# A change to a kernel

A Trainium2 kernel in raw Bass. Each change is traced through the code before it is run; then its result is given, and at the end why.

## The inputs

From the reference program:

~~~python
kernel_name = 'mk_decoder_postln_d2_seqx_r8_7f5523'
~~~

The reference program's inputs, by name, type and shape:

~~~text
x: float32 [16, 256, 128]
ctx_768: float32 [16, 1601, 96]
L0_attn_qkv_w: float32 [384, 128]
L0_attn_out_w: float32 [128, 128]
L0_attn_out_b: float32 [128]
L0_xattn_w_q: float32 [128, 128]
L0_xattn_b_q: float32 [128]
L0_xattn_w_k: float32 [96, 128]
L0_xattn_b_k: float32 [128]
L0_xattn_w_v: float32 [96, 128]
L0_xattn_b_v: float32 [128]
L0_xattn_w_o: float32 [128, 128]
L0_xattn_b_o: float32 [128]
L0_ffn_gate_w: float32 [32, 128]
L0_ffn_e_bias: float32 [32]
L0_ffn_up_w: float32 [32, 64, 128]
L0_ffn_down_w: float32 [32, 128, 64]
L0_ffn_shared_up_w: float32 [256, 128]
L0_ffn_shared_down_w: float32 [128, 256]
L1_attn_A_log: float32 [128, 16]
L1_attn_B_mat: float32 [128, 16]
L1_attn_C_mat: float32 [128, 16]
L1_attn_D_vec: float32 [128]
L1_attn_W_dt: float32 [128, 128]
L1_attn_b_dt: float32 [128]
L1_xattn_Wq: float32 [128, 128]
L1_xattn_bq: float32 [128]
L1_xattn_Wkv: float32 [256, 96]
L1_xattn_bkv: float32 [256]
L1_xattn_Wo: float32 [128, 128]
L1_xattn_bo: float32 [128]
L1_ffn_W_fc: float32 [512, 128]
L1_ffn_b_fc: float32 [512]
L1_ffn_A_fc: float32 [16, 128]
L1_ffn_B_fc: float32 [512, 16]
L1_ffn_W_proj: float32 [128, 512]
L1_ffn_b_proj: float32 [128]
L1_ffn_A_proj: float32 [16, 512]
L1_ffn_B_proj: float32 [128, 16]
~~~

## The kernel

This version passes the check below. Parts that the changes do not touch are left out, as marked.

~~~python
from contextlib import ExitStack
import numpy as np
import concourse.bass as bass
from concourse import mybir
F32 = mybir.dt.float32
BF16 = mybir.dt.bfloat16
ALU = mybir.AluOpType
ACT = mybir.ActivationFunctionType
AX = mybir.AxisListType
P = 128
B, S, D = 16, 256, 128
H, DH = 16, 8
NKV, DC = 1601, 96
QT = S // P
NT = B * QT
EPS = 1e-5
SCALE = 1.0 / float(np.sqrt(np.float32(DH)))
PARTS = 3
STACK = PARTS * PARTS * DH
MROW = 96
KROWS = MROW + PARTS
TWO_ONES = 0x3F803F80
# ... lines 23 to 28 left out
class Attention:
    def __init__(self, name, keys):
        self.name = name
        self.keys = keys
        self.cross = keys != S
# ... lines 34 to 39 left out
        self.nb = H * self.units
# ... lines 41 to 46 left out
        if self.cross:
# ... lines 48 to 52 left out
            self.ksplit = [(s, min(256, keys - s)) for s in range(0, keys, 256)]
        else:
# ... lines 55 to 57 left out
            self.ksplit = [(0, keys)]
        self.prep = ["XT"] + (["CT0", "CT1"] if self.cross else []) + ["Q", "K0"] + (["K1"] if self.cross else [])
        self.values = ["V0", "V1"] if self.cross else ["V0"]
        self.reader = {"A": "dve", "XT": "act", "CT0": "dve", "CT1": "dve", "Q": "dve", "K0": "dve",
                       "K1": "dve", "V0": "dve", "V1": "dve", "ONT": "act", "OUT": "dve"}
        self.pro = self._prologue()
        self.plans = {"pro": self.pro, "first": self._iteration(False, True), "loop": self._iteration(True, True),
                      "last": self._iteration(True, False)}
        self.ring = {p: [e for slot in plan for e in slot if e[0] in self.reader]
                     for p, plan in self.plans.items()}
        self.n_pro = len(self.ring["pro"])
        self.n_first = len(self.ring["first"])
        self.n_loop = len(self.ring["loop"])
        assert self.n_loop % 2 == 0
    def _prologue(self):
        slots = [[(k, 0)] for k in self.prep[:-1] if k not in ("K0", "K1")]
        slots += [[("SPLIT_Q", 0)]]
        slots += [[(k, 0)] for k in self.prep if k in ("K0", "K1")]
        slots += [[("SPLIT_K", 0, j)] for j in range(len(self.ksplit))]
        slots += [[(k, 0)] for k in self.values]
        slots += [[("VX", h, 0)] for h in range(2)]
# ... lines 79 to 81 left out
    def _iteration(self, has_before, has_next):
        n, u = self.nb, self.units
# ... lines 84 to 86 left out
        if has_before:
            for step, at in self._end():
                slots[at].append((*step, -1))
# ... lines 90 to 92 left out
        for h in range(H - 2):
            slots[h * u + (4 if self.cross else 0)].append(("VX", h + 2, 0))
        if has_next:
            nxt = 1
            if self.cross:
                at = {"XT": 1, "CT0": u + 1, "CT1": 2 * u + 1, "Q": u + 5, "K0": 3 * u + 1, "K1": 4 * u + 3,
                      "V0": 13 * u + 3, "V1": 14 * u + 3}
                slots[3 * u + 2].append(("SPLIT_Q", nxt))
                for j in range(len(self.ksplit)):
                    slots[4 * u + 6 * j + 1].append(("SPLIT_K", nxt, j))
            else:
                at = {"XT": 0, "Q": 1, "K0": 2, "V0": 14}
                slots[2].append(("SPLIT_Q", nxt))
                slots[3].append(("SPLIT_K", nxt, 0))
            for k, s in at.items():
                slots[s].append((k, nxt))
            for h in range(2):
                slots[15 * u + 3 * h + 1 if self.cross else n - 1].append(("VX", h, 1))
        for h in range(H):
# ... lines 112 to 115 left out
            if has_next or hm < H:
                at = h * u + (5 if h in (0, H - 1) else 4) if self.cross else (4 if h == 3 else h)
                slots[at].append(("MT", hm % H, hm // H))
        for h in range(H):
            for j in range(self.pvs):
                at = h * u + min(2 * j + 1, u - 1) + 2
                if at < n:
                    slots[at].append(("PV", h, j, 0))
            if h % PAIR == PAIR - 1 and (h + 1) * u + 1 < n:
                slots[(h + 1) * u + 1].append(("EV", h, 0))
        if not has_next:
            for step, at in self._end():
                slots[n + at].append((*step, 0))
        assert has_next is False or not any(slots[n:])
        return slots if not has_next else slots[:n]
    def _end(self):
        n, u = self.nb, self.units
        steps = []
        for at in range(n, n + 4):
            steps += [(("FOLD", h), at - n) for h in range(1, H, PAIR) if (h + 1) * u + 3 == at]
            steps += [(("PV", h, j), at - n) for h in range(H) for j in range(self.pvs)
                      if h * u + min(2 * j + 1, u - 1) + 2 == at]
# ... lines 138 to 143 stand in the diff
        return {"pro": k, "first": self.n_pro + k}.get(
            part, self.n_pro + self.n_first + self.n_loop * (i - 1) + k)
    def released(self, part, k, i, who):
        count = lambda units: sum(self.reader[e[0]] == who for e in units)
        here = count(self.ring[part][:k])
        if part == "pro":
            return here
        if part == "first":
            return count(self.ring["pro"]) + here
        return count(self.ring["pro"]) + count(self.ring["first"]) + (i - 1) * count(self.ring["loop"]) + here
def attention(nc, top, cfg, X, ident_f, ident_b, ones_row, fold, ctx_dram, wts):
    n = cfg.name
    with ExitStack() as ctx:
        def sb(name, shape, dt):
            return ctx.enter_context(nc.sbuf_tensor(f"{n}_{name}", shape, dt))
        def pb(name, shape, dt):
            return ctx.enter_context(nc.psum_tensor(f"{n}_{name}", shape, dt))
        def sem(name):
            return top.enter_context(nc.semaphore(f"{n}_{name}"))
        NK, U, NB = cfg.keys, cfg.units, cfg.nb
        NKP = NK + NK % 2
        GROUPS, GH, GP = cfg.groups, cfg.gh, cfg.gp
        KD = DC + 1 if cfg.cross else D
# ... lines 167 to 170 left out
        bq = sb("bq", [D, 1], F32)
        bo = sb("bo", [1, D], F32)
# ... lines 173 to 175 left out
        xT = sb("xT", [D, S], F32)
        C = sb("C", [P, cfg.nch, DC], F32) if cfg.cross else None
        cT = sb("cT", [DC + 1, NK], F32) if cfg.cross else xT
        qf = sb("qf", [D, S], F32)
        kf = sb("kf", [D, NK], F32)
        res = sb("res", [D, 512], F32)
        qparts = sb("qparts", [D, PARTS, S], BF16)
        kparts = sb("kparts", [D, PARTS, NKP], BF16)
        Qs = [sb(f"Q{j}", [KROWS, H, S], BF16) for j in range(cfg.bufs)]
        Ks = [sb(f"K{j}", [KROWS, H, NKP], BF16) for j in range(cfg.bufs)]
# ... lines 186 to 190 left out
        mp = sb("mp", [P, cfg.keep, QT, PARTS + 1], BF16)
        Pr = sb("Pr", [P, cfg.npr, 2 * S], F32)
        OTs = sb("OTs", [32 * cfg.quads, 2, S], F32)
        rden = sb("rden", [P, QT * H], F32)
        On = sb("On", [P, QT, D], F32)
        OnT = sb("OnT", [D, S], F32)
# ... lines 197 to 202 left out
        one = sb("one", [P, 1], F32)
        seen = sb("seen", [P, 1], F32)
        ring = pb("ring", [P, 2, 1024], F32)
        sT = pb("sT", [P, 2, 512], F32)
        oT = pb("oT", [P, S], F32)
# ... lines 208 to 213 left out
        rows_set = sem("rows_set")
# ... lines 215 to 217 left out
        by = {"dve": sem("ring_dve"), "act": sem("ring_act")}
        split_q = sem("split_q")
        split_k = sem("split_k")
        stacked = [sem(f"stacked{g}") for g in range(GROUPS)]
# ... lines 222 to 236 left out
        tensors = dict(wq=wq, wk=wk, wv=wv, wo=wo, bq=bq, bo=bo, raw=raw, raw_k=raw_k)
        NPV = cfg.nw
        PV = cfg.pvs
        READY = wts.n_ready + (5 if cfg.cross else 3) + cfg.keep
        SQ = 4 * 1
        SK = 4 * len(cfg.ksplit)
        STK = 16 * 18
        NVE = len(cfg.values)
        def fill_wait(pe, part, k, i):
            if k >= 2:
                who = cfg.reader[cfg.ring[part][k - 2][0]]
                pe.wait_ge(by[who], cfg.released(part, k - 1, i, who))
            elif part != "pro":
                two = [cfg.reader[e[0]] for e in cfg.ring["pro" if part == "first" else "first"][-2:]]
                who = two[k]
                pe.wait_ge(by[who], cfg.released(part, 0, i, who) - (1 if k == 0 and two[1] == who else 0))
        def parts_of(eng, body):
            body("pro", cfg.plans["pro"], 0, 0)
            body("first", cfg.plans["first"], 0, 0)
            assert (B - 2) % cfg.bufs == 0
            with eng.Fori(0, (B - 2) // cfg.bufs) as j:
                for k in range(cfg.bufs):
                    body("loop", cfg.plans["loop"], cfg.bufs * j + k + 1, (k + 1) % cfg.bufs)
# ... lines 260 to 265 stand in the diff
            loads = wts.loads(tensors)
            for dst, src in loads:
                sp.dma_start(dst, src, allow_slow_non_contiguous=True).then_inc(w_loaded, 16)
            def load_x(b):
                src = X[:, QT * b:QT * (b + 1), :] if isinstance(b, int) else X[:, bass.ds(b * QT, QT), :]
                sp.dma_start(xs[:, :, :], src).then_inc(xs_ready, 16)
            def load_ctx(b):
                full = (NK // P) * P
                if isinstance(b, int):
                    src = ctx_dram[b:b + 1]
                else:
                    src = ctx_dram[bass.ds(b, 1)]
                sp.dma_start(C[:, 0:NK // P, :],
                             src[:, 0:full, :].rearrange("o (c p) f -> p (o c) f", p=P)).then_inc(ctx_in, 16)
                sp.dma_start(C[0:NK - full, NK // P, :],
                             src[:, full:NK, :].rearrange("o p f -> (o p) f")).then_inc(ctx_in, 16)
            def stack(g, buf=0):
                for parts, dst, side, w in ((qparts, Qs[buf], 0, S), (kparts, Ks[buf], 1, NK)):
                    for a in range(PARTS):
                        for b in range(PARTS):
                            r = (a * PARTS + b) * DH
                            sp.dma_start(dst[r:r + DH, g * GH:(g + 1) * GH, 0:w],
                                         parts[g * GP:(g + 1) * GP, a if side else b, 0:w])\
                              .then_inc(stacked[g], 16)
            load_x(0)
            if cfg.cross:
                load_ctx(0)
            sp.wait_ge(rows_set, 2 * cfg.bufs)
            sp.wait_ge(split_q, SQ)
            sp.wait_ge(split_k, SK)
            stack(0)
            load_x(1)
            if cfg.cross:
                load_ctx(1)
                stack(1)
            def body(i, buf, has_next):
                sp.wait_ge(split_k, SK * (i + 2))
                if has_next:
                    load_x(i + 2)
                    if cfg.cross:
                        load_ctx(i + 2)
                if cfg.cross:
# ... lines 308 to 315 left out
            if cfg.cross:
# ... lines 317 to 320 left out
                with sp.Fori(0, (B - 4) // 2) as j:
                    for k in range(2):
                        body(2 * j + k + 1, k % 2, True)
                body(B - 3, B % 2, True)
            body(B - 2, (B - 1) % cfg.bufs, False)
        @block.gpsimd
        def _(pool):
            pool.memset(half_neg[:, :], -0.5).then_inc(w_ready, 1)
            pool.memset(eps[:, :], EPS).then_inc(w_ready, 1)
            pool.memset(one[:, :], 1.0).then_inc(w_ready, 1)
            if cfg.cross:
                pool.memset(Vf[:, cfg.nch - 1, :, :], 0.0).then_inc(w_ready, 1)
            pool.memset(V32[:, :, :, :], 0.0).then_inc(v_zero, 1)
            pool.wait_ge(v_zero, 1)
            for k in range(cfg.keep):
# ... lines 336 to 351 stand in the diff
                    for e in slot:
                        ring_now = k_ring
# ... lines 354 to 379 stand in the diff
                            if nxt or part == "pro":
                                vn = max(m for m, x in enumerate(cfg.ring[part]) if x[0] in ("V0", "V1"))
                                pool.wait_ge(by["dve"], cfg.released(part, vn + 1, i, "dve"))
                            if part == "pro":
                                pool.wait_ge(w_ready, READY)
                            if part != "pro" and not (part == "first" and not nxt and h < cfg.keep):
                                pool.wait_ge(weighed, (gh - cfg.keep + 1) * PV)
                            pool.tensor_tensor(V32[:, h % cfg.keep, :, (h % 2) * VR:(h % 2) * VR + DH], Vf[:, :, h, :],
                                               one[:, :].unsqueeze(2).broadcast_to([P, cfg.nch, DH]), ALU.mult).then_inc(v_ready, 1)
                        if e[0] == "A" and e[2] == cfg.max_units - 1:
                            h = e[1]
                            gh = (i + e[3]) * H + h
                            sl = h % cfg.keep
                            ones = one[:, :].broadcast_to([P, QT])
                            if cfg.cross:
                                pool.wait_ge(max_done, gh + 1)
                            else:
                                pool.wait_ge(by["dve"], cfg.released(part, ring_now + 1, i, "dve"))
                            if not ((part == "pro" or part == "first" and not e[3]) and h < cfg.keep):
                                pool.wait_ge(max_turned, gh - cfg.keep + 1)
                            pool.tensor_tensor(mp[:, sl, :, 0], nm[:, sl, :], ones, ALU.mult).then_inc(max_split, 1)
                            pool.wait_ge(max_split, 4 * gh + 1)
                            pool.tensor_tensor(mres[:, sl, :], nm[:, sl, :], mp[:, sl, :, 0],
                                               ALU.subtract).then_inc(max_split, 1)
                            pool.wait_ge(max_split, 4 * gh + 2)
                            pool.tensor_tensor(mp[:, sl, :, 1], mres[:, sl, :], ones,
                                               ALU.mult).then_inc(max_split, 1)
                            pool.wait_ge(max_split, 4 * gh + 3)
                            pool.tensor_tensor(mp[:, sl, :, 2], mres[:, sl, :], mp[:, sl, :, 1],
                                               ALU.subtract).then_inc(max_split, 1)
# ... lines 410 to 418 left out
        def _(pe):
            wts.turn(pe, tensors, ring, w_loaded, w_turned, ident_f)
            pe.wait_ge(w_ready, READY)
            def body(part, plan, i, buf):
# ... lines 423 to 425 left out
                for slot in plan:
                    for e in slot:
                        op = e[0]
                        if op in cfg.reader:
                            fill_wait(pe, part, k, i)
                            R = ring[:, cfg.ring_slot(part, k), :]
                            k += 1
                        nb = i if part == "pro" else i + 1
                        if op == "XT":
                            pe.wait_ge(xs_ready, 16 * (nb + 1))
                            for t in range(QT):
                                mm = pe.transpose(R[:, t * P:(t + 1) * P], xs[:, t, :], ident_f[:, :])
                            mm.then_inc(filled, 1)
                        elif op in ("CT0", "CT1"):
                            if op == "CT0":
                                pe.wait_ge(ctx_in, 32 * (nb + 1))
                            lo, hi = (0, 8) if op == "CT0" else (8, cfg.nch)
                            for c in range(lo, hi):
                                r = rows(c)
                                mm = pe.transpose(R[0:DC, (c - lo) * P:(c - lo) * P + r], C[0:r, c, :],
                                                  ident_f[0:r, 0:r])
                            mm.then_inc(filled, 1)
                        elif op == "Q":
                            pe.wait_ge(by["act"], cfg.released(part, 1 + [x[0] for x in cfg.ring[part]].index("XT"),
                                                               i, "act"))
                            pe.matmul(R[:, 0:S], wq[:, :], xT[:, :], start=True, stop=True).then_inc(filled, 1)
                        elif op in ("K0", "K1"):
                            names = [x[0] for x in cfg.ring[part]]
                            if op == "K0" and cfg.cross:
                                pe.wait_ge(by["dve"], cfg.released(part, 1 + names.index("CT1"), i, "dve"))
                            lo, hi = (0, min(1024, NK)) if op == "K0" else (1024, NK)
# ... lines 457 to 468 left out
                        elif op == "A":
                            _, h, m, nxt = e
                            b = i + nxt
                            Q, K = Qs[(buf + nxt) % cfg.bufs], Ks[(buf + nxt) % cfg.bufs]
                            if m == 0 and h % GH == 0:
                                pe.wait_ge(stacked[h // GH], STK * (b + 1))
# ... lines 475 to 500 left out
                        elif op == "B":
                            Q, K = Qs[buf], Ks[buf]
# ... lines 503 to 512 left out
                        elif op == "PV":
# ... lines 514 to 521 left out
                            for c in range(2 * first, min(2 * end, cfg.nch)):
                                r = rows(c)
                                slot = (h * U + c // 2) % cfg.npr
                                alone = cfg.cross and c == cfg.nch - 1
                                for q, s, w in ([(q, q * S // 4, S // 4) for q in range(4)] if alone else
                                                [(c % 4, 0, S)]):
                                    mm = pe.matmul(oT[32 * q:32 * q + 32, s:s + w], V32[0:r, h % cfg.keep, c, :],
                                                   Pr[0:r, slot, (c % 2) * S + s:(c % 2) * S + s + w],
# ... lines 530 to 546 left out
                        elif op == "ONT":
                            pe.wait_ge(on_ready, i + e[1] + 1)
                            for t in range(QT):
                                mm = pe.transpose(R[:, t * P:(t + 1) * P], On[:, t, :], ident_f[:, :])
                            mm.then_inc(filled, 1)
                        elif op == "OUT":
                            pe.wait_ge(by["act"], cfg.released(part, k - 1, i, "act"))
                            for t in range(QT):
                                pe.matmul(R[:, t * D:(t + 1) * D], OnT[:, t * P:(t + 1) * P], wo[:, :],
                                          start=(t == 0), stop=False, skip_group_check=True)
                                mm = pe.matmul(R[:, t * D:(t + 1) * D], ones_row[:, :], bo[:, :],
# ... lines 558 to 561 left out
        def _(act):
            def body(part, plan, i, buf):
                k = 0
                for slot in plan:
                    for e in slot:
                        op = e[0]
                        if op in cfg.reader:
                            R = ring[:, cfg.ring_slot(part, k), :]
# ... lines 570 to 572 left out
                        if op == "XT":
                            act.activation(xT[:, :], R[:, 0:S], ACT.Copy).then_inc(by["act"], 1)
                        elif op == "MT":
# ... lines 576 to 578 left out
                            Q = Qs[(buf + nxt) % cfg.bufs]
                            if part == "pro":
                                act.wait_ge(rows_set, 3 * cfg.bufs)
                            act.activation(Q[MROW:KROWS, h, :], mrow[0:PARTS, :], ACT.Copy).then_inc(max_rows, 1)
                        elif op == "B":
# ... lines 584 to 594 left out
                            act.activation(Pr[0:r, g % cfg.npr, 0:nchunk * S], sT[0:r, g % 2, 0:nchunk * S],
# ... lines 596 to 598 left out
                            gh = (i + d) * H + h
                            act.wait_ge(weighed, (gh + 1) * PV)
                            gp = (i + d) * (H // PAIR) + h // PAIR
                            if h >= 2 * PAIR or part != "first":
                                act.wait_ge(folded, gp - 1)
                            act.activation(OTs[:, h // PAIR % 2, :], oT[0:32 * cfg.quads, :],
                                           ACT.Copy).then_inc(o_out, 1)
                        elif op == "ONT":
                            act.activation(OnT[:, :], R[:, 0:S], ACT.Copy).then_inc(by["act"], 1)
            parts_of(act, body)
        @block.vector
        def _(dve):
            wts.place(dve, tensors, ring,
# ... lines 612 to 624 stand in the diff
                    for e in slot:
                        op = e[0]
                        if op in cfg.reader:
                            R = ring[:, cfg.ring_slot(part, k), :]
                            if cfg.reader[op] == "dve":
# ... lines 630 to 637 stand in the diff
                        elif op in ("K0", "K1"):
                            if op == "K0" and part != "pro":
                                dve.wait_ge(split_k, SK * nb)
                            lo, hi = (0, min(1024, NK)) if op == "K0" else (1024, NK)
                            dve.tensor_copy(kf[:, lo:hi], R[:, 0:hi - lo]).then_inc(by["dve"], 1)
                        elif op == "Q":
                            if part != "pro":
                                dve.wait_ge(split_q, SQ * nb)
                            if part == "pro":
                                dve.wait_ge(w_ready, READY)
                            dve.tensor_scalar(qf[:, :], R[:, 0:S], bq[:, 0:1], SCALE, ALU.add, ALU.mult)\
                               .then_inc(by["dve"], 1)
                        elif op in ("V0", "V1"):
                            lo, hi = (0, min(8, cfg.nch)) if op == "V0" else (8, cfg.nch)
                            if part == "pro":
# ... lines 653 to 664 left out
                            last.then_inc(by["dve"], 1)
                        elif op == "A":
# ... lines 667 to 669 left out
                            if m == 0 and not ((part == "pro" or part == "first" and not nxt) and h < cfg.keep):
                                dve.wait_ge(max_split, 4 * (gh - cfg.keep + 1))
                            if cfg.cross:
                                t, half = m // 2, m % 2
                                dve.tensor_reduce(
                                    nm4[:, sl, t, half:half + 1],
                                    R.rearrange("p (j n) -> p j n", j=2)[:, :, 0:cfg.block],
                                    AX.XY, ALU.max, negate=True).then_inc(by["dve"], 1)
                                if m == cfg.max_units - 1:
                                    dve.wait_ge(by["dve"], cfg.released(part, k, i, "dve"))
                                    dve.tensor_tensor(nm[:, sl, :], nm4[:, sl, :, 0], nm4[:, sl, :, 1],
                                                      ALU.min).then_inc(max_done, 1)
                            else:
                                dve.tensor_reduce(
                                    nm[:, sl, :], R.rearrange("p (t n) -> p t n", t=2)[:, :, 0:NK],
                                    AX.X, ALU.max, negate=True).then_inc(by["dve"], 1)
                        elif op == "ON":
# ... lines 687 to 691 left out
                            dve.tensor_tensor(
                                On[:, :, :].rearrange("p t (h d) -> p (t h) d", d=DH),
                                om[:, :, :, 0:DH].rearrange("p t h d -> p (t h) d"),
                                rden[:, :].unsqueeze(2).broadcast_to([P, QT * H, DH]),
                                ALU.mult).then_inc(on_ready, 1)
                        elif op == "OUT":
                            b = i + e[1]
                            xb = X[:, 2 * b:2 * b + 2, :] if isinstance(b, int) else X[:, bass.ds(b * 2, 2), :]
                            dve.tensor_tensor(y[:, :, :], R[:, 0:QT * D].rearrange("p (t f) -> p t f", t=QT),
                                              xb, ALU.add).then_inc(by["dve"], 1)
                            dve.wait_ge(by["dve"], cfg.released(part, k, i, "dve"))
# ... lines 703 to 708 left out
                        elif op == "LN":
                            b = i + e[1]
                            dve.wait_ge(ln_pool, 2 * b + 2)
                            for t in range(QT):
                                xo = X[:, 2 * b + t, :] if isinstance(b, int) else X[:, bass.ds(b * 2 + t, 1), :]
                                dve.tensor_scalar(xo, y[:, t, :] if isinstance(b, int) else y[:, t:t + 1, :],
                                                  mv[:, t, 0:1], rstd[:, t:t + 1],
                                                  ALU.subtract, ALU.mult).then_inc(ln_dve, 1)
            parts_of(dve, body)
class SelfWeights:
# ... lines 719 to 721 left out
    def loads(self, t):
        return [(t["raw"][:, 0:3, :], self.qkv_w.rearrange("(j p) c -> p j c", p=P)),
                (t["raw"][:, 3, :], self.out_w),
                (t["bo"][:, :], self.out_b.rearrange("(o n) -> o n", o=1))]
# ... lines 726 to 730 left out
    def place(self, dve, t, ring, w_loaded, w_turned, w_ready):
        dve.wait_ge(w_turned, 1)
        for j, w in enumerate((t["wq"], t["wk"])):
            dve.tensor_copy(as_groups(w[:, :], 1), heads_to_groups(ring[:, 0, j * D:(j + 1) * D], 1)).then_inc(w_ready, 1)
        for j, w in ((2, t["wv"]), (3, t["wo"])):
            dve.tensor_copy(w[:, :], ring[:, 0, j * D:(j + 1) * D]).then_inc(w_ready, 1)
        dve.memset(t["bq"][:, :], 0.0).then_inc(w_ready, 1)
GROUPS = 2
class CrossWeightsIn:
    n_ready = 3
    def __init__(self, w_q, b_q, w_k, b_k, w_v, b_v, w_o, b_o):
        self.w_q, self.b_q, self.w_k, self.b_k = w_q, b_q, w_k, b_k
        self.w_v, self.b_v, self.w_o, self.b_o = w_v, b_v, w_o, b_o
    def loads(self, t):
        row = lambda v: v.rearrange("(o n) -> o n", o=1)
        return [(t["raw"][:, 0, :], self.w_q),
                (t["raw"][0:DC, 1, :], self.w_k), (t["raw"][DC:DC + 1, 1, :], row(self.b_k)),
                (t["raw"][0:DC, 2, :], self.w_v), (t["raw"][DC:DC + 1, 2, :], row(self.b_v)),
                (t["wo"][:, :], self.w_o), (t["bo"][:, :], row(self.b_o))] + bias_in_groups(t["bq"], self.b_q)
    def turn(self, pe, t, ring, w_loaded, w_turned, ident_f):
        pe.wait_ge(w_loaded, 16 * (7 + GROUPS))
    def place(self, dve, t, ring, w_loaded, w_turned, w_ready):
        dve.wait_ge(w_loaded, 16 * (7 + GROUPS))
        raw = t["raw"]
        dve.tensor_copy(as_groups(t["wq"][:, :], GROUPS), heads_to_groups(raw[:, 0, :], GROUPS)).then_inc(w_ready, 1)
        dve.tensor_copy(as_groups(t["wk"][:, :], GROUPS), heads_to_groups(raw[0:DC + 1, 1, :], GROUPS)).then_inc(w_ready, 1)
        dve.tensor_copy(t["wv"][:, :], raw[0:DC + 1, 2, :]).then_inc(w_ready, 1)
class CrossWeightsOut:
    n_ready = 4
    def __init__(self, Wq, bq, Wkv, bkv, Wo, bo):
        self.Wq, self.bq, self.Wkv, self.bkv, self.Wo, self.bo = Wq, bq, Wkv, bkv, Wo, bo
    def loads(self, t):
        return [(t["raw"][:, 0, :], self.Wq), (t["raw"][:, 1, :], self.Wo),
                (t["raw_k"][:, :, 0:DC], self.Wkv.rearrange("(j p) c -> p j c", p=P)),
                (t["raw_k"][:, :, DC], self.bkv.rearrange("(j p) -> p j", p=P)),
                (t["bo"][:, :], self.bo.rearrange("(o n) -> o n", o=1))] + bias_in_groups(t["bq"], self.bq)
    def turn(self, pe, t, ring, w_loaded, w_turned, ident_f):
        pe.wait_ge(w_loaded, 16 * (5 + GROUPS))
        for j in range(2):
            pe.transpose(ring[:, 0, j * D:(j + 1) * D], t["raw"][:, j, :], ident_f[:, :])
        for j in range(2):
            mm = pe.transpose(ring[0:DC + 1, 0, 512 + j * P:512 + (j + 1) * P], t["raw_k"][:, j, :], ident_f[:, :])
        mm.then_inc(w_turned, 1)
    def place(self, dve, t, ring, w_loaded, w_turned, w_ready):
        dve.wait_ge(w_turned, 1)
        dve.tensor_copy(as_groups(t["wq"][:, :], GROUPS), heads_to_groups(ring[:, 0, 0:D], GROUPS)).then_inc(w_ready, 1)
        dve.tensor_copy(t["wo"][:, :], ring[:, 0, D:2 * D]).then_inc(w_ready, 1)
        kv = ring[0:DC + 1, 0, 512:512 + 2 * D].rearrange("p (g l s d) -> p s g d l", g=GROUPS, s=2, d=DH)
        dve.tensor_copy(as_groups(t["wk"][:, :], GROUPS), kv[:, 0]).then_inc(w_ready, 1)
        v = ring[0:DC + 1, 0, 512:512 + 2 * D].rearrange("p (h s d) -> p s h d", h=H, s=2)
        dve.tensor_copy(t["wv"][:, :].rearrange("p (h d) -> p h d", h=H), v[:, 1]).then_inc(w_ready, 1)
# ... lines 782 to 784 left out
def constants(nc, ctx, x_dram, X, ident_f, ident_b, ones_row, fold):
    x_in = ctx.enter_context(nc.semaphore("x_in"))
    set_ = ctx.enter_context(nc.semaphore("constants_set"))
    block = nc.Block()
    with block:
# ... lines 790 to 799 left out
        def _(pool):
            pool.memset(ident_f[:, :], 0.0).then_inc(set_, 1)
            pool.memset(ident_b[:, :], 0.0).then_inc(set_, 1)
            pool.memset(ones_row[:, :], 1.0).then_inc(set_, 1)
# ... lines 804 to 812 left out
def store(nc, ctx, X, out):
    stored = ctx.enter_context(nc.semaphore("stored"))
    with nc.Block() as block:
        @block.sync
        def _(sp):
            sp.dma_start(out.rearrange("b (t p) f -> p (b t) f", p=P), X[:, :, :]).then_inc(stored, 16)
            sp.wait_ge(stored, 16)
T = B * S
# ... lines 821 to 829 left out
def experts(nc, top, X, ident_f, ident_b, a):
    NC = NE * MI // P
    NCH = NC + SI // P
    with ExitStack() as ctx:
        def sb(name, shape, dt):
            return ctx.enter_context(nc.sbuf_tensor(f"moe_{name}", shape, dt))
        def sem(name):
            return top.enter_context(nc.semaphore(f"moe_{name}"))
# ... lines 838 to 868 left out
        seen = sb("seen", [P, 1], F32)
# ... lines 870 to 894 left out
        def took(n, eng):
            if n >= 4:
                eng.wait_ge(took_act if n % 2 == 0 else took_dve, (n - 4) // 2 + 1)
        def half(eng, j, n):
            copy = (lambda o, s: eng.activation(o, s, ACT.Copy)) if n % 2 == 0 else eng.tensor_copy
            sm = took_act if n % 2 == 0 else took_dve
# ... lines 901 to 909 left out
            ins.then_inc(sm, 1)
# ... lines 911 to 923 left out
        def _(pool):
# ... lines 925 to 936 left out
            with pool.Fori(0, NBLK) as i:
                for m in range(NCH):
                    q = m % 3
                    if m < NC:
                        pool.wait_ge(scaled, i * NC + m + 1)
                        pool.tensor_tensor(hh[:, q, :], r[:, q, :], rc[:, q, :], ALU.mult).then_inc(hidden, 1)
                    else:
                        pool.wait_ge(relu, i * NCH + m + 1)
                        pool.tensor_tensor(hh[:, q, :], r[:, q, :], r[:, q, :], ALU.mult).then_inc(hidden, 1)
# ... lines 946 to 950 left out
        def _(pe):
            pe.wait_ge(loaded, 16 * 6)
            n = 0
            pe.transpose(bank[:, 0, 0:NE], raw_gate[:, :], ident_f[0:NE, 0:NE]).then_inc(turned, 1)
# ... lines 955 to 983 left out
            pe.wait_ge(consts, 3 + PARTS * P // MI)
# ... lines 985 to 1126 left out
def layernorm(dve, y, X, i, stats, mv, rstd, ln_dve, at, ln_pool, pool_at, seen):
    dve.wait_ge(ln_dve, at)
    for t in range(BT):
        dve.bn_stats(stats[:, t, :], y[:, t, :]).then_inc(ln_dve, 1)
    dve.wait_ge(ln_dve, at + BT)
# ... lines 1132 to 1139 left out
def state_space(nc, top, X, ident_f, A_log, B_mat, C_mat, D_vec, W_dt, b_dt):
    with ExitStack() as ctx:
        def sb(name, shape, dt):
            return ctx.enter_context(nc.sbuf_tensor(f"ssm_{name}", shape, dt))
        def sem(name):
            return top.enter_context(nc.semaphore(f"ssm_{name}"))
# ... lines 1146 to 1168 left out
        seen = sb("seen", [P, 1], F32)
# ... lines 1170 to 1192 left out
        def _(sp):
            for dst, src in ((raw_w[:, :], W_dt), (a_log[:, :], A_log), (bmat[:, :], B_mat),
                             (cmat[:, 0:N], C_mat), (cmat[:, N:N + 1], D_vec.rearrange("(p o) -> p o", o=1)),
                             (bias[:, :], b_dt.rearrange("(p o) -> p o", o=1))):
                sp.dma_start(dst, src, allow_slow_non_contiguous=True).then_inc(loaded, 16)
# ... lines 1198 to 1208 left out
        def _(pe):
# ... lines 1210 to 1215 left out
            pe.transpose(bank[:, 0, 0:D], raw_w[:, :], ident_f[:, :]).then_inc(turned, 1)
# ... lines 1217 to 1265 left out
        def _(dve):
# ... lines 1267 to 1270 left out
            dve.tensor_tensor(cmat[:, 0:N], cmat[:, 0:N], bmat[:, :], ALU.mult).then_inc(diags, 1)
# ... lines 1272 to 1278 left out
            dve.tensor_tensor(diag[:, :, :], ident_f[:, :].unsqueeze(1).broadcast_to([D, N + 1, D]),
                              cmat[:, :].unsqueeze(2).broadcast_to([D, N + 1, D]), ALU.mult).then_inc(diags, 1)
            dve.wait_ge(w_ready, 2)
            dve.tensor_scalar(neg_a[:, 0:N], neg_a[:, 0:N], -1.0, None, ALU.mult).then_inc(diags, 1)
# ... lines 1283 to 1289 left out
            for c in range(4):
# ... lines 1291 to 1296 left out
                dve.scalar_tensor_tensor(e, one_e, -1.0, e, ALU.add, ALU.subtract).then_inc(softs, 1)
                dve.scalar_tensor_tensor(dt[:, cols], dt[:, cols], 0.0, ln, ALU.max, ALU.add).then_inc(softs, 1)
                dve.wait_ge(softs, 5 * c + 2)
                dve.tensor_tensor(e, e, inv, ALU.mult).then_inc(softs, 1)
                dve.wait_ge(softs, 5 * c + 4)
                dve.tensor_tensor(dt[:, cols], dt[:, cols], e, ALU.subtract).then_inc(softs, 1)
                dve.wait_ge(softs, 5 * c + 5)
                dve.tensor_tensor(dtu[:, cols], dt[:, cols], u[:, cols], ALU.mult)
            for h in range(2):
                dve.memset(decay[:, h, :].rearrange("p (b s) -> p b s", s=S)[:, :, 0:1], 0.0).then_inc(scanned, 1)
            dve.wait_ge(scanned, 2)
            dve.wait_ge(rated, 2)
            with dve.Fori(0, N // 2) as i:
                for k in range(2):
                    n = 2 * i + k
                    for h in range(2):
                        dve.wait_ge(decayed, 2 * n + h + 1)
                        dve.wait_ge(added, 2 * n + h + 1)
                        dve.tensor_tensor_scan(state[:, h, :], decay[:, h, :], dtu[:, h * HALF:(h + 1) * HALF], 0.0,
                                               ALU.mult, ALU.add).then_inc(scanned, 1)
# ... lines 1317 to 1325 left out
def feed_forward(nc, top, X, ident_f, ones_row, W_fc, b_fc, A_fc, B_fc, W_proj, b_proj, A_proj, B_proj):
    with ExitStack() as ctx:
        def sb(name, shape, dt):
            return ctx.enter_context(nc.sbuf_tensor(f"ffn_{name}", shape, dt))
        def sem(name):
            return top.enter_context(nc.semaphore(f"ffn_{name}"))
# ... lines 1332 to 1358 left out
        seen = sb("seen", [P, 1], F32)
# ... lines 1360 to 1376 left out
        def _(sp):
            for dst, src in ((raw[:, 0, :, :], W_fc.rearrange("(c p) i -> p c i", p=P)),
# ... lines 1379 to 1383 left out
                sp.dma_start(dst, src, allow_slow_non_contiguous=True).then_inc(loaded, 16)
# ... lines 1385 to 1397 left out
        def _(pe):
# ... lines 1399 to 1404 left out
            for c in range(FC):
                mm = pe.transpose(bank[0:R, 0, c * P:(c + 1) * P], b_fc_raw[:, c, :], ident_f[:, :])
            mm = pe.transpose(bank[0:R, 1, 0:D], b_proj_raw[:, :], ident_f[:, :])
# ... lines 1408 to 1410 left out
            for c in range(FC):
                o = bank[:, 2, c * P:(c + 1) * P]
                pe.matmul(o, quant[:, 0, c, :], ident_f[:, :], start=(c == 0), stop=False, skip_group_check=True)
# ... lines 1414 to 1416 left out
            for c in range(FC):
                o = bank[:, 3, c * D:(c + 1) * D]
                pe.matmul(o, quant[:, 1, c, :], ident_f[:, :], start=(c == 0), stop=False, skip_group_check=True)
# ... lines 1420 to 1423 left out
            with pe.Fori(0, NBLK) as i:
# ... lines 1425 to 1428 left out
                for t in range(BT):
                    pe.matmul(bank[:, 4, t * D:(t + 1) * D], ones_row[:, :], bias2[:, :],
# ... lines 1431 to 1456 left out
        def _(dve):
# ... lines 1458 to 1464 left out
            both = lambda x: x[:, :].unsqueeze(2).broadcast_to([P, 2, F])
            link(dve.tensor_reduce(peak[:, :], flat(raw), AX.X, ALU.max, apply_absolute_value=True))
            dve.wait_ge(peaked, 1)
            link(dve.tensor_scalar(scale[:, :], peaks[:, :], 1.0 / QMAX, None, ALU.mult))
            link(dve.reciprocal(peak[:, :], scale[:, :]))
            link(dve.tensor_tensor(flat(quant), flat(raw), both(peak), ALU.mult))
            link(dve.tensor_scalar(quant[:, :, :, :], quant[:, :, :, :], ROUND, -ROUND, ALU.add, ALU.add))
            link(dve.tensor_scalar(quant[:, :, :, :], quant[:, :, :, :], QMAX, -QMAX - 1.0, ALU.min, ALU.max))
            link(dve.tensor_tensor(flat(quant), flat(quant), both(scale), ALU.mult))
            link(dve.tensor_tensor(flat(tmp), flat(quant), flat(raw), ALU.subtract))
# ... lines 1475 to 1477 left out
            with dve.Fori(0, NBLK) as i:
                dve.wait_ge(summed, i + 1)
                dve.tensor_tensor(y[:, :, :], bank[:, 4, :].rearrange("p (t f) -> p t f", t=BT), tiles(X, i),
                                  ALU.add).then_inc(ln_dve, 1)
                layernorm(dve, y, X, i, stats, mv, rstd, ln_dve, i * per + 1, ln_pool, 2 * i + 2, seen)
                dve.wait_ge(ln_dve, i * per + per)
def build(nc, a, out):
    with ExitStack() as ctx:
        def sb(name, shape, dt):
            return ctx.enter_context(nc.sbuf_tensor(name, shape, dt))
        X = sb("X", [P, NT, D], F32)
        ident_f = sb("ident_f", [P, P], F32)
        ident_b = sb("ident_b", [P, P], BF16)
        ones_row = sb("ones_row", [1, P], F32)
        fold = sb("fold", [P, PAIR * VR], F32)
        constants(nc, ctx, a["x"], X, ident_f, ident_b, ones_row, fold)
        common = (X, ident_f, ident_b, ones_row, fold)
        attention(nc, ctx, Attention("self", S), *common, None,
                  SelfWeights(a["L0_attn_qkv_w"], a["L0_attn_out_w"], a["L0_attn_out_b"]))
        attention(nc, ctx, Attention("cross0", NKV), *common, a["ctx_768"],
              CrossWeightsIn(*(a["L0_xattn_" + k] for k in
                               ("w_q", "b_q", "w_k", "b_k", "w_v", "b_v", "w_o", "b_o"))))
        experts(nc, ctx, X, ident_f, ident_b, a)
        state_space(nc, ctx, X, ident_f, *(a["L1_attn_" + k] for k in
                                           ("A_log", "B_mat", "C_mat", "D_vec", "W_dt", "b_dt")))
        attention(nc, ctx, Attention("cross1", NKV), *common, a["ctx_768"],
              CrossWeightsOut(*(a["L1_xattn_" + k] for k in ("Wq", "bq", "Wkv", "bkv", "Wo", "bo"))))
        feed_forward(nc, ctx, X, ident_f, ones_row, *(a["L1_ffn_" + k] for k in
                     ("W_fc", "b_fc", "A_fc", "B_fc", "W_proj", "b_proj", "A_proj", "B_proj")))
        store(nc, ctx, X, out)
_INS = ["x", "ctx_768", "L0_attn_qkv_w", "L0_attn_out_w", "L0_attn_out_b", "L0_xattn_w_q", "L0_xattn_b_q",
        "L0_xattn_w_k", "L0_xattn_b_k", "L0_xattn_w_v", "L0_xattn_b_v", "L0_xattn_w_o", "L0_xattn_b_o",
        "L0_ffn_gate_w", "L0_ffn_e_bias", "L0_ffn_up_w", "L0_ffn_down_w", "L0_ffn_shared_up_w",
        "L0_ffn_shared_down_w", "L1_attn_A_log", "L1_attn_B_mat", "L1_attn_C_mat", "L1_attn_D_vec",
        "L1_attn_W_dt", "L1_attn_b_dt", "L1_xattn_Wq", "L1_xattn_bq", "L1_xattn_Wkv", "L1_xattn_bkv",
        "L1_xattn_Wo", "L1_xattn_bo", "L1_ffn_W_fc", "L1_ffn_b_fc", "L1_ffn_A_fc", "L1_ffn_B_fc",
        "L1_ffn_W_proj", "L1_ffn_b_proj", "L1_ffn_A_proj", "L1_ffn_B_proj"]
def kernel(**inputs):
    import numpy as _np
    import concourse.bacc as _bacc
    from concourse import mybir as _mybir
    from concourse.bass_utils import run_bass_kernel_spmd as _run
    nc = _bacc.Bacc("TRN2", target_bir_lowering=False, num_devices=1)
    arrays, args = {}, {}
    for name in _INS:
        a = _np.ascontiguousarray(inputs[name])
        arrays[f"in_{name}_dram"] = a
        args[name] = nc.dram_tensor(f"in_{name}_dram", a.shape, _mybir.dt.from_np(a.dtype),
                                    kind="ExternalInput").ap()
    out = nc.dram_tensor("out_dram", arrays["in_x_dram"].shape, _mybir.dt.float32, kind="ExternalOutput").ap()
    build(nc, args, out)
    r = _run(nc, [arrays], core_ids=[0])
    return r.results[0]["out_dram"]
~~~

## The check

Each version is built for the chip and then run in the instruction-level simulator with its race detector on. The run must end, and the outputs must be finite and agree with the reference within bounds. A version can fail by a data race, a semaphore race, a deadlock, NaN or inf, wrong values, a read of memory that it has not written, or a refusal by the build. The simulator fills memory that was never written with NaN and refuses most reads of bytes that still belong to an earlier tile. The race detector takes semaphore waits and drains, with what follows from them, as order. Queue order serves between TensorE's matmuls and transposes, except in the row-tile case below; on another engine it does not order a compute instruction's write after an earlier compute instruction's read, whatever the distance. It also counts as data races, when nothing orders them, two engines on one PSUM bank and 32-partition quadrant, reads included; two matmuls from different row tiles of one tiling mode into one bank and quadrant; and two Pool instructions in which different Q7 cores both read or both write the same 16 partitions, the cores being counted from each operand's start partition. A wait on an engine's compute instruction covers its earlier compute instructions. Most reads of SBUF or PSUM bytes last written under another tensor's name are refused, padding included.

## Change 1, to the kernel above

~~~diff
--- before.py
+++ after.py
@@ -138,6 +138,8 @@
             steps += [(("EV", h), at - n) for h in range(1, H, PAIR) if (h + 1) * u + 1 == at]
         last = 5 if self.cross else 4
         return steps + [(("ON",), 3), (("ONT",), last + 1), (("OUT",), last + 3), (("LN",), last + 6)]
+    def splitter(self, part):
+        return "pool" if self.cross and part != "pro" else "dve"
     def ring_slot(self, part, k):
         return {"pro": k, "first": self.n_pro + k}.get(part, self.n_pro + self.n_first + k) % 2
     def ring_at(self, part, k, i):
@@ -260,6 +262,38 @@
             body("last", cfg.plans["last"], B - 1, (B - 1) % cfg.bufs)
         def rows(c):
             return cfg.chunks[c][1]
+        def split(eng, src, dst, sm, at):
+            r = res[:, 0:src.shape[1]]
+            ones = one[:, :].broadcast_to([P, src.shape[1]])
+            eng.tensor_tensor(dst[0], src, ones, ALU.mult).then_inc(sm, 1)
+            eng.wait_ge(sm, at + 1)
+            eng.tensor_tensor(r, src, dst[0], ALU.subtract).then_inc(sm, 1)
+            eng.wait_ge(sm, at + 2)
+            eng.tensor_tensor(dst[1], r, ones, ALU.mult).then_inc(sm, 1)
+            eng.wait_ge(sm, at + 3)
+            eng.tensor_tensor(dst[2], r, dst[1], ALU.subtract).then_inc(sm, 1)
+        def split_step(eng, e, part, i):
+            nb = i if part == "pro" else i + 1
+            if e[0] == "SPLIT_Q":
+                qn = [j for j, x in enumerate(cfg.ring[part]) if x[0] == "Q"][0]
+                eng.wait_ge(by["dve"], cfg.released(part, qn + 1, i, "dve"))
+                if part != "pro":
+                    for g in range(GROUPS):
+                        eng.wait_ge(stacked[g], STK * (i + 1))
+                    eng.wait_ge(split_k, SK * nb)
+                split(eng, qf[:, :], [qparts[:, a, :] for a in range(PARTS)], split_q, SQ * nb)
+            if e[0] == "SPLIT_K":
+                j = e[2]
+                unit = "K0" if cfg.ksplit[j][0] + cfg.ksplit[j][1] <= 1024 else "K1"
+                kn = [x[0] for x in cfg.ring[part]].index(unit)
+                eng.wait_ge(by["dve"], cfg.released(part, kn + 1, i, "dve"))
+                if j == 0:
+                    eng.wait_ge(split_q, SQ * (nb + 1))
+                else:
+                    eng.wait_ge(split_k, SK * nb + 4 * j)
+                s, w = cfg.ksplit[j]
+                split(eng, kf[:, s:s + w], [kparts[:, a, s:s + w] for a in range(PARTS)],
+                      split_k, SK * nb + 4 * j)
         block = ctx.enter_context(nc.Block())
         @block.sync
         def _(sp):
@@ -336,16 +370,10 @@
                 end = (k % PAIR + 1) * VR
                 pool.memset(V32[:, k, :, end - 1:end], 1.0).then_inc(w_ready, 1)
             pool.wait_ge(w_ready, READY)
-            def split(src, dst, sm, at):
-                r = res[:, 0:src.shape[1]]
-                ones = one[:, :].broadcast_to([P, src.shape[1]])
-                pool.tensor_tensor(dst[0], src, ones, ALU.mult).then_inc(sm, 1)
-                pool.wait_ge(sm, at + 1)
-                pool.tensor_tensor(r, src, dst[0], ALU.subtract).then_inc(sm, 1)
-                pool.wait_ge(sm, at + 2)
-                pool.tensor_tensor(dst[1], r, ones, ALU.mult).then_inc(sm, 1)
-                pool.wait_ge(sm, at + 3)
-                pool.tensor_tensor(dst[2], r, dst[1], ALU.subtract).then_inc(sm, 1)
+            rows_above = [(T[64:MROW, :, :], 0) for T in Qs + Ks] + [(T[MROW:KROWS, :, :], TWO_ONES) for T in Ks]
+            for k, (r, v) in enumerate(rows_above):
+                pool.memset(r.rearrange("p h n -> p (h n)").bitcast(mybir.dt.uint32), v).then_inc(rows_set, 1)
+                pool.wait_ge(rows_set, k + 1)
             def body(part, plan, i, buf):
                 k_ring = 0
                 for slot in plan:
@@ -354,26 +382,8 @@
                         if e[0] in cfg.reader:
                             k_ring += 1
                         nb = i if part == "pro" else i + 1
-                        if e[0] == "SPLIT_Q":
-                            qn = [j for j, x in enumerate(cfg.ring[part]) if x[0] == "Q"][0]
-                            pool.wait_ge(by["dve"], cfg.released(part, qn + 1, i, "dve"))
-                            if part != "pro":
-                                for g in range(GROUPS):
-                                    pool.wait_ge(stacked[g], STK * (i + 1))
-                                pool.wait_ge(split_k, SK * nb)
-                            split(qf[:, :], [qparts[:, a, :] for a in range(PARTS)], split_q, SQ * nb)
-                        if e[0] == "SPLIT_K":
-                            j = e[2]
-                            unit = "K0" if cfg.ksplit[j][0] + cfg.ksplit[j][1] <= 1024 else "K1"
-                            kn = [x[0] for x in cfg.ring[part]].index(unit)
-                            pool.wait_ge(by["dve"], cfg.released(part, kn + 1, i, "dve"))
-                            if j == 0:
-                                pool.wait_ge(split_q, SQ * (nb + 1))
-                            else:
-                                pool.wait_ge(split_k, SK * nb + 4 * j)
-                            s, w = cfg.ksplit[j]
-                            split(kf[:, s:s + w], [kparts[:, a, s:s + w] for a in range(PARTS)],
-                                  split_k, SK * nb + 4 * j)
+                        if e[0] in ("SPLIT_Q", "SPLIT_K") and cfg.splitter(part) == "pool":
+                            split_step(pool, e, part, i)
                         if e[0] == "VX":
                             _, h, nxt = e
                             gh = (i + nxt) * H + h
@@ -612,13 +622,6 @@
                          w_loaded, w_turned, w_ready)
             if cfg.cross:
                 dve.memset(cT[DC:DC + 1, :], 1.0).then_inc(w_ready, 1)
-            def set_rows():
-                for T in Qs + Ks:
-                    dve.memset(T[64:MROW, :, :].rearrange("p h n -> p (h n)").bitcast(mybir.dt.uint32), 0)\
-                       .then_inc(rows_set, 1)
-                for T in Ks:
-                    dve.memset(T[MROW:KROWS, :, :].rearrange("p h n -> p (h n)").bitcast(mybir.dt.uint32),
-                               TWO_ONES).then_inc(rows_set, 1)
             def body(part, plan, i, buf):
                 k = 0
                 for slot in plan:
@@ -630,8 +633,8 @@
                                 dve.wait_ge(filled, cfg.ring_at(part, k, i) + 1)
                             k += 1
                         nb = i if part == "pro" else i + 1
-                        if op == "VX" and part == "pro" and e[1] == 0:
-                            set_rows()
+                        if op in ("SPLIT_Q", "SPLIT_K") and cfg.splitter(part) == "dve":
+                            split_step(dve, e, part, i)
                         if op in ("CT0", "CT1"):
                             lo, hi = (0, 1024) if op == "CT0" else (1024, NK)
                             dve.tensor_copy(cT[0:DC, lo:hi], R[0:DC, 0:hi - lo]).then_inc(by["dve"], 1)
~~~

### Trace

1. The diff, hunk by hunk.
   - `splitter(part)` is new: "pool" for cross parts other than "pro", otherwise "dve".
   - `split` and `split_step` move to the scope of `attention` with an `eng` argument. They touch `res`, `one`, `qf`, `kf`, `qparts`, `kparts`, `split_q`, `split_k`, `stacked` and `by["dve"]`.
   - In the Pool setup, `rows_above` memsets run on `Qs`/`Ks` partitions 64:96 and on `Ks` partitions 96:99, counted on `rows_set`.
   - The Pool body calls `split_step` only when the splitter is Pool.
   - DVE loses `set_rows()` and gains the `split_step` call.

2. Does DVE read `one` before Pool writes it? The prologue slot order is XT, (CT0, CT1), Q, SPLIT_Q, K0, (K1), SPLIT_K. The DVE Q branch runs `dve.wait_ge(w_ready, READY)` when `part == "pro"`, and it precedes SPLIT_Q. For cross the count is `n_ready + 5 + keep`: Pool gives half_neg, eps, one and Vf, DVE gives the cT memset, and `keep` come from V32. For self it is `n_ready + 3 + keep`. READY therefore needs the increment of `one`, which closes this.

3. DVE split in the prologue, cross, nb = 0.
   - SPLIT_Q waits on `by["dve"]` at `released(pro, qn+1)`, which counts CT0, CT1 and Q = 3. All three are earlier on DVE.
   - With `at` = 0: multiply into `qparts[0]`, wait 1, subtract into `res`, wait 2, multiply into part 1, wait 3, subtract into part 2. Each read after a write on DVE has a semaphore wait; the Trainium skill's VectorE page says that the DRAIN does not make such a read safe.
   - K0 and K1 then write `kf`, which has no earlier reader.
   - SPLIT_K j=0 waits for `split_q` 4, which covers the last read of `res`. j=1 waits for `split_k` 4.
   - `ksplit` for 1601 keys is six slices of 256 and one of 65, so SK = 28. The last slice starts at 24 and ends at 28. Its source is K1 (1536 + 65 = 1601 > 1024), and K1 was waited for.

4. Handover in cross: can Pool's increments meet DVE's on `split_q` or `split_k`?
   - In "first", i = 0 and nb = 1. Pool waits for `by["dve"]` covering Q of "first", then `stacked[g]` at 288, then `split_k` 28.
   - The DVE Q of "first" follows all the prologue splits on DVE, and a wait on an engine's compute instruction covers its earlier compute instructions.
   - Pool then raises `split_q` from 4 and waits for 5, 6, 7. Its SPLIT_K starts at 28 after `split_q` 8. No DVE increment remains outstanding.
   - `res` is safe through `split_k` 28. `qparts` and `kparts` are safe from the stack DMAs through `stacked`. The counters have one writer at a time.

5. Self, every part on DVE: do its new waits need something later in its own queue?
   - Slot positions in an iteration are Q at 1, SPLIT_Q at 2 (appended before K0 in that slot), K0 at 2, SPLIT_K at 3.
   - For "first", i = 0: Q waits for `split_q` 4. SPLIT_Q waits for the by-count of Q, already issued. It then waits for `stacked` at 288, met by the SP's `stack(0)`, which depends on the prologue's `split_q` 4, `split_k` 4 and `rows_set`. Last comes `split_k` 4.
   - K0 waits for `split_k` 4, and SPLIT_K for `split_q` 8.
   - A middle trip, i = 7: `stacked` must reach 288·8 = 2304. That stack serves batch 7, whose SPLIT_K ran on DVE in iteration 6. PE's A units of batch 7 also wait for 2304. The SP body's wait for stacking batch i+1 is `split_k` at SK·(i+2), and DVE reaches it afterwards without a circular need. Buffer waits inside the SP body are left out; the printed dependence shows no cycle.
   - At i = 14 the last split raises the counts to 64. "last" has no SPLIT, because `has_next` is False.

6. WAR on DVE in self: rewriting `qf` is guarded by `split_q` SQ·nb, `kf` by `split_k` SK·nb, and `res` by the `split_k` wait in SPLIT_Q and the `split_q` wait in SPLIT_K. `qparts` and `kparts` are guarded by `stacked`. Queue order alone is never relied on.

7. The moved row memsets, in values and size. The view spans `H * NKP` bf16 elements, and NKP = 1602 is even, so the cross K view is 12816 words. 0x3F803F80 has set bits only between 29 and 7, a 23-bit span, so even an fp32 route for the constant keeps it exact. Both halves are bf16 1.0. The targets are SBUF, which Pool may write.

8. Could different Q7 cores collide? Counting cores from the start partition, a memset at 64 gives partitions 64:80 to core 0, while the V32 memset from partition 0 gave them to core 4. Before the first row memset Pool waits on `w_ready` at READY, which needs the last `keep` V32 memsets and covers the earlier ones. Each row memset is followed by `pool.wait_ge(rows_set, k + 1)`, the last included, so the body's full-height Pool operations are also ordered. The GPSIMD page of the Trainium skill warns that consecutive Pool instructions are no barrier; here a completion wait separates every pair.

9. Who consumed the old `rows_set` order?
   - SP waits for 2·bufs: the list places all of `Qs + Ks` first, so rows 64:72 are zeroed before the stack DMAs overwrite them.
   - ACT's prologue MT waits for 3·bufs, which includes the ones rows in Ks, and later `max_rows` follows it. PE's wait in B falls in left-out lines, and the change does not alter it.
   - The memsets now run before Pool's body, the first 2·bufs of them when nothing else has touched Qs or Ks.

10. Did the old late `rows_set` also protect `load_x(1)` and `load_ctx(1)`? They overwrite `xs` and `C`, read only by the XT and CT transposes. SP's `split_k` wait follows DVE's Q, which needs XT through ACT and PE, and CT0/CT1 through DVE. V reads `cT` or `xT`, not `C` or `xs`. No cover is lost.

11. Pool loses the prologue split waits. Its next work there, VX, waits on `by["dve"]` for V0/V1 and on READY by itself, and its A work waits on DVE. In cross, Pool's first split waits are those in step 4. Nothing printed leaned on the removed ones.

12. Operands on DVE: fp32 `qf` and `kf`, the broadcast `one`, bf16 parts and fp32 `res`, all in SBUF starting at partition 0, so the two inputs share a start quadrant. No buffer grows.

13. Weighing: no fault emerges. The riskiest new access is the Pool memset at partitions 64:96 after full-height Pool writes, closed by `pool.wait_ge(w_ready, READY)` and `pool.wait_ge(rows_set, k + 1)`. Next is the DVE-to-Pool handover of `split_q`, closed by the `by["dve"]` wait in `split_step`. The forecast is a pass, with some doubt left by the omitted SP buffer waits.

Verdict before the run: it passes the check (chance of passing: 87 in 100).

### Result

The version passed the check.

## Why change 1 passed

A near version failed with a data race:

~~~text
RaceCondition: Serialization hazard (Pool instruction with Q7 core 4 writing SBUF partitions 64-79 then Pool instruction with Q7 core 0 writing SBUF partitions 64-79): the earlier instruction is Pool instruction #23 and engine Pool is only synchronized with Pool instructions through #19 when the current instruction issues; two Q7 cores both reading, or both writing, the same 16 SBUF partitions at the same time can corrupt data and hang the Pool engine (seen on trn2 hardware). Make the Pool engine wait for the earlier instruction's completion before it issues the current one.
Earlier instruction:
[cut]
~~~

From that version to this one (the hunks that bear on the fault; 2 others are left out):

~~~diff
--- before.py
+++ after.py
@@ -370,11 +370,9 @@
                 end = (k % PAIR + 1) * VR
                 pool.memset(V32[:, k, :, end - 1:end], 1.0).then_inc(w_ready, 1)
-            for T in Qs + Ks:
-                pool.memset(T[64:MROW, :, :].rearrange("p h n -> p (h n)").bitcast(mybir.dt.uint32), 0)\
-                    .then_inc(rows_set, 1)
-            for T in Ks:
-                pool.memset(T[MROW:KROWS, :, :].rearrange("p h n -> p (h n)").bitcast(mybir.dt.uint32),
-                            TWO_ONES).then_inc(rows_set, 1)
             pool.wait_ge(w_ready, READY)
+            rows_above = [(T[64:MROW, :, :], 0) for T in Qs + Ks] + [(T[MROW:KROWS, :, :], TWO_ONES) for T in Ks]
+            for k, (r, v) in enumerate(rows_above):
+                pool.memset(r.rearrange("p h n -> p (h n)").bitcast(mybir.dt.uint32), v).then_inc(rows_set, 1)
+                pool.wait_ge(rows_set, k + 1)
             def body(part, plan, i, buf):
                 k_ring = 0
~~~

The place most likely to break was the Pool setup. The `V32` memsets start at partition 0, so core 4 writes partitions 64-79. A memset of `T[64:MROW, :, :]` starts at 64, so core 0 writes those same partitions. Queue order does not separate the cores.

The near version issued its row memsets before `pool.wait_ge(w_ready, READY)`, with only `pool.wait_ge(v_zero, 1)` behind them. Its message names core 4 and then core 0 on 64-79, with Pool synchronized only through #19. The pair is likely the last `V32` ones memset (#23) and the first row memset. The rule comes from the check and the message. The Trainium skill's GPSIMD page agrees that consecutive Pool instructions are no barrier.

Here the READY wait comes first. READY is the full total of increments: for cross, `n_ready`, four Pool memsets, one `cT` memset and `keep` ones memsets, so it covers them all. `pool.wait_ge(rows_set, k + 1)` then follows each row memset, the last included, before the full-height work in the body.

The moved splits hold as well. Each dependent step waits on `sm`. In cross, Pool takes over from DVE only after `by["dve"]` covers the Q of "first", with `split_q` at 4 and `split_k` at 28.

The trace in hindsight. The forecast was right, and step 8 decided it: it named core 4 against core 0, the READY wait that the near version lacks before its first row memset, and the `rows_set` wait that it lacks after each row memset.

Step 8 goes too far with "a completion wait separates every pair". The memsets of `half_neg`, `eps` and `one` follow each other with no wait. They have the same start partition, so each core keeps its own partitions. The statement holds for the row memsets.

The other recounts stand: 3 DVE releases, SK = 28, 2304 at i = 7, 64 at i = 14, and 12816 words.

Step 5 rested partly on left-out SP waits, and step 10's "V reads `cT` or `xT`" on left-out PE lines. The pass settles these for the simulator; a chip run is not run.

To carry over. When memsets that start at a non-zero partition move to Pool, count the Q7 cores from each start, and look for a completion wait between them and the full-height Pool instructions before and after. When a serial chain is split between two engines, check that one wait covers the first engine's last increment before the second raises the same semaphore.
